# A change to a kernel

A Trainium2 kernel in raw Bass. Each change is traced through the code before it is run; then its result is given, and at the end why.

## The inputs

From the reference program:

~~~python
kernel_name = 'mk_gnn_preln_d1_gnn_r16_14283c'
_drawn_inputs = setup_inputs
def setup_inputs(seed: int=0):
    np.random.seed(seed)
    _w = jnp.asarray
    def _rec_inputs():
        import jax
        import jax.numpy as jnp
        _gk = jax.random.key(seed)
        x = -0.000202 + 1 * jax.random.normal(jax.random.fold_in(_gk, 1), (6250, 128), jnp.float32)
        src = jax.random.randint(jax.random.fold_in(_gk, 2), (200000,), 0, 6250, jnp.int32)
        dst = jnp.minimum((6250 * jax.random.uniform(jax.random.fold_in(_gk, 3), (200000,)) ** 2.0).astype(jnp.int32), 99999)
        _o = jnp.argsort(dst, stable=True)
        src = src[_o]
        dst = dst[_o]
        return (x, src, dst)
    x, src, dst = _rec_inputs()
    def _L0_gnn_setup():
        import jax, jax.numpy as jnp
        import numpy as np
        N = 3125
        E = 50000
        DIN = 128
        H = 256
        DOUT = 128
        NEG_SLOPE = 0.01
        def _lin(key, din, dout):
            return jax.random.normal(key, (din, dout), jnp.float32) * (1.0 / np.sqrt(din))
        def _sage_conv(x, src, dst, Wl, bl, Wr):
            agg = jax.ops.segment_max(x[src], dst, num_segments=x.shape[0])
            agg = jnp.where(jnp.isfinite(agg), agg, 0.0)
            return agg @ Wl + bl + x @ Wr
        key = jax.random.key(seed)
        ks = jax.random.split(key, 10)
        return {'x': jax.random.normal(ks[0], (N, DIN), jnp.float32), 'edge_index': jax.random.randint(ks[1], (2, E), 0, N, dtype=jnp.int64), 'Wl1': _lin(ks[2], DIN, H), 'bl1': jnp.zeros((H,), jnp.float32), 'Wr1': _lin(ks[3], DIN, H), 'Wl2': _lin(ks[4], H, H), 'bl2': jnp.zeros((H,), jnp.float32), 'Wr2': _lin(ks[5], H, H), 'Wl3': _lin(ks[6], H, DOUT), 'bl3': jnp.zeros((DOUT,), jnp.float32), 'Wr3': _lin(ks[7], H, DOUT)}
    _L0_gnn_all = _L0_gnn_setup()
    _L0_gnn_in = {k: v for k, v in _L0_gnn_all.items() if k in ('Wl1', 'bl1', 'Wr1', 'Wl2', 'bl2', 'Wr2', 'Wl3', 'bl3', 'Wr3')}
    del _L0_gnn_all
    return {'x': x, 'src': src, 'dst': dst, 'L0_gnn_Wl1': _L0_gnn_in['Wl1'], 'L0_gnn_bl1': _L0_gnn_in['bl1'], 'L0_gnn_Wr1': _L0_gnn_in['Wr1'], 'L0_gnn_Wl2': _L0_gnn_in['Wl2'], 'L0_gnn_bl2': _L0_gnn_in['bl2'], 'L0_gnn_Wr2': _L0_gnn_in['Wr2'], 'L0_gnn_Wl3': _L0_gnn_in['Wl3'], 'L0_gnn_bl3': _L0_gnn_in['bl3'], 'L0_gnn_Wr3': _L0_gnn_in['Wr3']}
def setup_inputs(seed=0):
    import zlib
    import numpy as np
    out = dict(_drawn_inputs(seed))
    spreads = {'L0_gnn_bl1': (0.0, 0.27), 'L0_gnn_bl2': (0.0, 0.1), 'L0_gnn_bl3': (0.0, 0.285)}
    factors = {}
    for name, (base, spread) in spreads.items():
        noise = np.random.default_rng([zlib.crc32(name.encode()), seed]).standard_normal(out[name].shape)
        drawn = base * np.exp(spread * noise) if base else spread * noise
        out[name] = jnp.asarray(drawn.astype(out[name].dtype))
    for name, factor in factors.items():
        out[name] = (out[name] * factor).astype(out[name].dtype)
    return out
~~~

## The kernel

This version passes the check below. Parts that the changes do not touch are left out, as marked.

~~~python
from contextlib import ExitStack
import concourse.bass as bass
from concourse import mybir
ALU = mybir.AluOpType
ACT = mybir.ActivationFunctionType
AXIS = mybir.AxisListType
F32 = mybir.dt.float32
BF16 = mybir.dt.bfloat16
I32 = mybir.dt.int32
U32 = mybir.dt.uint32
P = 128
BLOCKS = 7
BLOCK_COLS = 8
RING_COLS = BLOCKS * BLOCK_COLS
CHAINS = 4
RUNS = CHAINS * P
BANK = 512
GROUPS = RING_COLS // CHAINS
BLOCK_GROUPS = BLOCK_COLS // CHAINS
TURNS = 2 * GROUPS + 1
STORES = 5
CHUNKS = (6, 11, 12, 12, 8)
ACT_TILES = (4, 8, 9, 8, 4)
POOL_TILES = (2, 3, 3, 4)
VARS_AFTER = (4, 8, 6, 3)
RECIPROCAL_AFTER = 4
DMA = 16
LOWEST = -3.4028234663852886e38
TOP_EXPONENT = 0x7F000000
SLOPE = 0.01
EPS = 1e-5
NO_NODE = 1 << 20
TILE_MASK = 0x7FFFFF80
def gnn_program(nc, x, src, dst, weights, out, nodes):
    NODES, F_IN = x.shape
    RUN = src.shape[1]
    edge_dst = dst[1:1 + src.shape[0] * RUN].rearrange("(r j) -> r j", j=RUN)
    dst_seen = bass.AP(dst.tensor, 0, [[RUN, P], [P * RUN, CHAINS], [1, RUN + 2]])
    COLS = CHAINS * RUN
    TILES = NODES // P
    STEPS = -(-COLS // RING_COLS)
    LAST = COLS - (STEPS - 1) * RING_COLS
    HEAD_STEPS = len(CHUNKS)
    FROM = [sum(CHUNKS[:s]) for s in range(HEAD_STEPS + 1)]
    PAIRS = TILES // 2
    END_TILES = -(-nodes // P)
    PAIR_TILES = [min(2, END_TILES - 2 * q) for q in range(PAIRS)]
# ... lines 48 to 52 left out
    F_MAX = max(max(s) for s in shapes)
    KC_MAX = F_MAX // P
    LATE_BLOCK = BLOCKS - 2
    LATE = LAST - LATE_BLOCK * BLOCK_COLS
    EARLY = COLS - LATE
    EARLY_GROUPS, LATE_GROUPS = EARLY // CHAINS, LATE // CHAINS
    NO_EDGES, EARLY_ROWS = 0, 1
    LATE_ROWS = EARLY_ROWS + P * EARLY
    PATCHED = LATE_ROWS + P * LATE
    LOG_ROWS = PATCHED + RUNS
    SIGNED = STEPS * BLOCKS + 1
    assert TILES % 2 == 0 and PAIRS % STORES == 0 and (BLOCKS - 1) * BLOCK_COLS < LAST
    assert LAST % CHAINS == 0 and KC_MAX * RUNS <= 2 * BANK and CHAINS * F_MAX <= 2 * BANK
    def width(b, last):
        return max(0, min(BLOCK_COLS, LAST - b * BLOCK_COLS)) if last else BLOCK_COLS
    def used_blocks(last):
        return [b for b in range(BLOCKS) if width(b, last)]
    OPENING = [CHAINS if b == LATE_BLOCK else width(b, True) for b in range(BLOCKS)]
    LANDED = [DMA * ((STEPS - 1) * BLOCK_COLS + OPENING[b]) for b in range(BLOCKS)]
    STORES_OF = [width(b, False) // CHAINS for b in range(BLOCKS)]
    LOGGED = [DMA * ((STEPS - 1) * STORES_OF[b] + width(b, True) // CHAINS) for b in range(BLOCKS)]
    tables = [nc.dram_tensor(f"features_{l}", (END_TILES * P, s[0]), F32).ap()
              for l, s in enumerate(shapes)]
    widths = sorted({s[0] for s in shapes})
    logs = {w: nc.dram_tensor(f"running_max_log_{w}", (LOG_ROWS, w), F32).ap() for w in widths}
    with ExitStack() as ctx:
        def sb(name, shape, dt=F32):
            return ctx.enter_context(nc.sbuf_tensor(name, shape, dt))
        def ps(name, shape, dt=F32):
            return ctx.enter_context(nc.psum_tensor(name, shape, dt))
        def sem(name):
            return ctx.enter_context(nc.semaphore(name))
# ... lines 85 to 102 left out
        PICK = CHAINS * 2 * P
# ... lines 104 to 119 left out
        part = sb("part", [P, 2])
        ident = sb("ident", [P, P])
        ones = sb("ones", [P, P])
        highest_fall = sb("highest_fall", [P, 1])
# ... lines 124 to 150 left out
        signs = [sb(f"signs{k}", [P, RUN], BF16) for k in range(2)]
        zeros = sb("zeros", [P, 2 * F_MAX])
        empty_row = sb("empty_row", [1, F_MAX])
        own_edges = sb("own_edges", [P, TILES])
# ... lines 155 to 166 left out
        banks = ps("banks", [P, 8, BANK])
        turn_ps = [banks[:, 0, :], banks[:, 6, :], banks[:, 7, :]]
        mm_ps = [banks[:, 1, :], banks[:, 2, :], banks[:, 3, :]]
        sum_ps = banks[:, 3:5, :].rearrange("p b f -> p (b f)")
        restart_ps = banks[:, 5, 0:RING_COLS]
# ... lines 172 to 178 left out
        dst_loaded, src_loaded, weights_loaded = sem("dst_loaded"), sem("src_loaded"), sem("weights_loaded")
# ... lines 180 to 200 left out
        in_turned, in_copied, own_mm, own_done = (
            sem("in_turned"), sem("in_copied"), sem("own_mm"), sem("own_done"))
# ... lines 203 to 212 left out
        BINS = NODES + 1
        SLOTS = BINS + P
        next_row = nc.dram_tensor("sort_next_row", (SLOTS, 1), F32).ap()
        sorted_src = nc.dram_tensor("sorted_src", (P * COLS, 1), I32).ap()
        sorted_dst = nc.dram_tensor("sorted_dst", (P * COLS, 1), I32).ap()
# ... lines 218 to 232 left out
        LAYERS = len(shapes)
        LOADS = 6
        CONSTS = 16 + 2 * CHAINS
        PREP = 21 + 2 * CHAINS
        ENDS = 12
        KEPT = 1 + LATE_GROUPS
        N_WEIGHTS = 3 * LAYERS * DMA
        CHUNKS_TO = [sum(k for k, _ in shapes[:l]) // P for l in range(LAYERS + 1)]
        PER_OUT = PAIRS // STORES * DMA
        FIRSTS = (STEPS - 1) * BLOCKS + sum(width(b, True) > CHAINS for b in range(BLOCKS))
        def log_block(l, step, b, at, columns):
            w = shapes[l][0]
            if isinstance(step, int) and step == STEPS - 1 and b >= LATE_BLOCK:
                late = logs[w][LATE_ROWS:PATCHED, :].rearrange("(p c) f -> p (c f)", p=P)
                at += (b - LATE_BLOCK) * BLOCK_COLS
                return late[:, at * w:(at + columns) * w]
            early = logs[w][EARLY_ROWS:LATE_ROWS, :].rearrange("(p c) f -> p (c f)", p=P)
            return early[:, bass.ds((step * BLOCKS + b) * (BLOCK_COLS * w) + at * w, columns * w)]
        def run_neighbours(runs):
            own_runs = runs.rearrange("(h p) j -> p h j", p=P)
            pairs = [(prev_last[1:P, :], own_runs[0:P - 1, :, RUN - 1]),
                     (prev_last[0:1, 1:CHAINS], own_runs[P - 1:P, 0:CHAINS - 1, RUN - 1]),
                     (next_first[0:P - 1, :], own_runs[1:P, :, 0]),
                     (next_first[P - 1:P, 0:CHAINS - 1], own_runs[0:1, 1:CHAINS, 0])]
            return pairs
        block = ctx.enter_context(nc.Block())
        @block.gpsimd
        def _(pool):
# ... lines 261 to 300 left out
            with pool.If(pool.value_load(unsorted[0:1, 0:1], min_val=0, max_val=1 << 24)):
# ... lines 302 to 312 left out
                with pool.Fori(0, COLS) as g:
                    sort_group(g, True)
                pool.wait_ge(sort_put[1], DMA * COLS)
                pool.wait_ge(sort_put[2], DMA * COLS)
# ... lines 317 to 325 left out
            for l, (w, _n) in enumerate(shapes):
                def open_layer():
                    if l == 0:
                        pool.wait_ge(h0_stored, DMA * HEAD_STEPS)
                        pool.wait_ge(block_scanned, SIGNED * l + 1)
                    else:
                        for b in reversed(range(STORES)):
                            pool.wait_ge(h_stored[b], PER_OUT * l)
                        pool.wait_ge(block_scanned, SIGNED * l + 1)
                        pool.wait_ge(logged[0], LOGGED[0] * l)
                def gather(i, first, last):
                    for b in used_blocks(last):
# ... lines 338 to 344 left out
                        for u in range(width(b, last)):
# ... lines 346 to 350 left out
                            ).then_inc(late_landed if last and b == LATE_BLOCK and u >= CHAINS else landed[b], DMA)
                gather(0, True, False)
                with pool.Fori(1, STEPS - 1) as i:
                    gather(i, False, False)
                gather(STEPS - 1, False, True)
                pool.wait_ge(prep_done, PREP)
                pool.wait_ge(empty_stored, DMA * len(widths))
# ... lines 358 to 374 left out
        def _(dve):
# ... lines 376 to 382 left out
            dve.memset(empty_row[:, :], LOWEST).then_inc(const_done, 1)
            dve.memset(zeros[:, :], 0.0).then_inc(const_done, 1)
            dve.memset(node_bits[:, 0:1], P - 1).then_inc(const_done, 1)
            dve.memset(node_bits[:, 1:2], TILE_MASK).then_inc(const_done, 1)
# ... lines 387 to 389 left out
            dve.wait_ge(const_done, 10)
            dve.tensor_scalar(ident[:, :], lane[:, 0:P], part[:, 0:1], None, ALU.is_equal).then_inc(const_done, 1)
            dve.tensor_scalar(node[:, 0, :], lane[:, 0:TILES], float(P), part[:, 0:1],
                              ALU.mult, ALU.add).then_inc(const_done, 1)
# ... lines 394 to 402 left out
            def statistics(s):
                dve.wait_ge(x_loaded[s], DMA)
                if s:
                    dve.wait_ge(var_done, FROM[s])
                for k in range(CHUNKS[s]):
                    if s and k == RECIPROCAL_AFTER:
                        normalise(s - 1)
                    dve.bn_stats(stats[:, k, :], x_all[:, FROM[s] + k, :]).then_inc(stats_done, 1)
                dve.wait_ge(stats_done, FROM[s + 1])
                for k in range(CHUNKS[s]):
                    dve.bn_aggr(mean_var[:, FROM[s] + k, :], stats[:, k, :]).then_inc(var_done, 1)
            def normalise(s):
                t = slice(FROM[s], FROM[s + 1])
                dve.wait_ge(std_done, s + 1)
                dve.reciprocal(rstd[:, t], std[:, t]).then_inc(norm_ready, 1)
                dve.wait_ge(norm_ready, 2 * s + 1)
                dve.scalar_tensor_tensor(out=shift[:, t], in0=mean_var[:, t, 0], scalar=-1.0,
                                         in1=rstd[:, t], op0=ALU.mult, op1=ALU.mult).then_inc(norm_ready, 1)
# ... lines 421 to 436 left out
            def stage_first():
                dve.tensor_copy(stage[:, 0:BLOCKS - 1, :].rearrange("p b (j h) -> p (b j) h", h=CHAINS),
                                src_runs.rearrange("p (h j) -> p j h", h=CHAINS)[:, 0:(BLOCKS - 1) * BLOCK_GROUPS, :]
                                ).then_inc(first_staged, 1)
            dve.wait_ge(src_loaded, DMA)
            stage_first()
            def restarts():
                dve.tensor_scalar(restart_turns[:, :, 1:RUN], falls[:, :, 1:RUN], 0.0, LOWEST,
                                  ALU.not_equal, ALU.mult).then_inc(restarted, 1)
# ... lines 446 to 484 left out
            with dve.If(dve.value_load(unsorted[0:1, 0:1], min_val=0, max_val=1 << 24)):
# ... lines 486 to 497 left out
                with dve.Fori(0, COLS) as g:
                    sort_group(g, True)
                dve.wait_ge(sort_done, DMA * (3 + LOADS))
                dve.tensor_tensor(falls, dst_w[:, :, 0:RUN], dst_runs, ALU.subtract).then_inc(sort_bins, 1)
# ... lines 502 to 561 left out
            for h in range(CHAINS):
                dve.tensor_scalar(diag[:, h, :], ident[:, :], passes[:, h:h + 1], None,
                                  ALU.mult).then_inc(pass_diag, 1)
            dve.wait_ge(pass_spread, 1)
            dve.tensor_scalar(pass_row[:, :], carry_ps[:, 0:RUNS],
                              -LOWEST, LOWEST, ALU.mult, ALU.add).then_inc(pass_diag, 1)
            for l, (w, n) in enumerate(shapes):
                kc = w // P
                def group(g):
                    at = g % GROUPS * CHAINS * w
                    return ring[:, at:at + CHAINS * w]
                across = [P, CHAINS, 2 * P]
                def pick_slot(i):
                    return picks[:, bass.ds(i * PICK, PICK)].rearrange("p (h v) -> p h v", h=CHAINS)
                def pick_from(i):
                    dve.tensor_tensor(pick_slot(i), lane_ps.unsqueeze(1).to_broadcast(across),
                                      pick_bounds[:, 0, bass.ds(i * CHAINS, CHAINS)].unsqueeze(2).to_broadcast(across),
                                      ALU.is_ge).then_inc(pick_lower, 1)
                def pick_not_below(i):
                    dve.wait_ge(pick_ready, i + 1)
                    dve.tensor_tensor(not_below[:, :, :], lane_ps.unsqueeze(1).to_broadcast(across),
                                      pick_bounds[:, 1, bass.ds(i * CHAINS, CHAINS)].unsqueeze(2).to_broadcast(across),
                                      ALU.is_ge).then_inc(pick_upper, 1)
                def pick_below(i):
                    dve.wait_ge(pick_lower, i + 1)
                    dve.wait_ge(pick_upper, i + 1)
                    dve.tensor_tensor(pick_slot(i), pick_slot(i), not_below[:, :, :],
                                      ALU.subtract).then_inc(pick_ready, 1)
                def stage_block(i, b, ahead):
                    dve.tensor_copy(stage[:, b, :],
                                    src_t[:, bass.ds((i + ahead) * RING_COLS + b * BLOCK_COLS, BLOCK_COLS)]
                                    ).then_inc(block_scanned, 1)
                def keep_lead(g):
                    dve.wait_ge(lead_kept, KEPT * l + g + 1)
                    dve.copy_predicated(late_lead[:, 0:CHAINS * w].rearrange("p (h f) -> p h f", h=CHAINS),
                                        lead_goes_on[:, g, :].unsqueeze(2).to_broadcast([P, CHAINS, w]),
                                        group(LAST // CHAINS - LATE_GROUPS + g).rearrange("p (h f) -> p h f", h=CHAINS)
                                        ).then_inc(lead_kept, 1)
                def scan_step(i, last, picking):
                    groups = LAST // CHAINS if last else GROUPS
                    for g in range(groups):
                        b, k = divmod(g, BLOCK_GROUPS)
                        carried = TURNS if g == 0 else 0
                        dve.wait_ge(turn, carried + 2 * g)
                        dve.tensor_tensor(
                            sum_ps[:, 0:CHAINS * w].rearrange("p (h f) -> p h f", h=CHAINS),
                            group(g - 1).rearrange("p (h f) -> p h f", h=CHAINS),
                            restart_ps[:, g * CHAINS:(g + 1) * CHAINS].unsqueeze(2).to_broadcast([P, CHAINS, w]),
                            ALU.add).then_inc(turn, 1)
                        if k:
                            dve.sem_inc(group_scanned, 1)
                        if g == groups - 1:
                            dve.wait_ge(turn, 2 * g + 1)
                            nxt = 0 if last else (i + 1) * RING_COLS
                            dve.tensor_copy(restart_ps, restart_all[:, bass.ds(nxt, RING_COLS)]).then_inc(turn, 1)
                        if k == 0:
                            dve.wait_ge(turn, carried + 2 * g + 1)
                            if b == 0:
                                stage_block(i, BLOCKS - 1, 0)
                            elif last:
                                stage_block(0, b - 1, 0)
                            else:
                                stage_block(i, b - 1, 1)
                            if last and g == groups - 1:
                                keep_lead(1)
                            dve.wait_ge(landed[b], i * (DMA * BLOCK_COLS) + (LANDED[b] * l + DMA * OPENING[b] if last else
                                                                               LANDED[b] * l + DMA * BLOCK_COLS))
                        elif last and b == LATE_BLOCK:
                            dve.wait_ge(turn, carried + 2 * g + 1)
                            keep_lead(0)
                            dve.wait_ge(late_landed, DMA * CHAINS * (l + 1))
                        dve.wait_ge(turn, carried + 2 * g + 1)
                        dve.tensor_tensor(group(g), sum_ps[:, 0:CHAINS * w], group(g), ALU.max).then_inc(turn, 1)
                        if g == 0:
                            dve.sem_inc(turn, -TURNS)
                        if picking and k and b == 1:
                            pick_from(i)
                        elif picking and k and b == 2:
                            pick_not_below(i)
                        elif picking and k and b == 3:
                            pick_below(i)
                    if last:
                        dve.wait_ge(turn, 2 * groups + 1)
                        dve.sem_inc(turn, -(2 * groups + 1))
                        dve.sem_inc(block_scanned, 1)
                        keep_lead(LATE_GROUPS - 1)
                def end_rows():
                    dve.wait_ge(below_counted, TILES + 2)
                    dve.wait_ge(run_kept, TILES)
                    of_run, of_chain, first = run_id[:, :, 0], run_id[:, :, 1], run_id[:, :, 2]
                    dve.tensor_tensor(own_edges[:, :], upto[:, :], below[:, :], ALU.subtract).then_inc(ends_step, 1)
                    dve.scalar_tensor_tensor(out=in_run[:, :], in0=of_run, scalar=float(EARLY), in1=of_chain,
                                             op0=ALU.mult, op1=ALU.add).then_inc(ends_step, 1)
                    dve.scalar_tensor_tensor(out=in_patch[:, :], in0=of_run, scalar=float(CHAINS), in1=of_chain,
                                             op0=ALU.mult, op1=ALU.add).then_inc(ends_step, 1)
                    dve.tensor_tensor(leads_run[:, :], first, node[:, 0, :], ALU.is_equal).then_inc(ends_step, 1)
                    dve.tensor_scalar(late_shift[:, :], of_run, float(LATE - EARLY), float((P - 1) * EARLY),
                                      ALU.mult, ALU.add).then_inc(ends_step, 1)
                    dve.wait_ge(ends_step, 5)
                    dve.scalar_tensor_tensor(out=in_run[:, :], in0=upto[:, :], scalar=CHAINS / 2, in1=in_run[:, :],
                                             op0=ALU.mult, op1=ALU.add).then_inc(ends_step, 1)
                    dve.scalar_tensor_tensor(out=late_shift[:, :], in0=upto[:, :],
                                             scalar=2.0 * (EARLY_GROUPS + 1) - RUN - 0.5, in1=late_shift[:, :],
                                             op0=ALU.is_ge, op1=ALU.mult).then_inc(ends_step, 1)
                    dve.wait_ge(ends_step, 7)
                    dve.scalar_tensor_tensor(out=in_run[:, :], in0=in_run[:, :],
                                             scalar=float(COLS // 2 - CHAINS + EARLY_ROWS), in1=late_shift[:, :],
                                             op0=ALU.add, op1=ALU.add).then_inc(ends_step, 1)
                    dve.wait_ge(ends_step, 8)
                    dve.scalar_tensor_tensor(out=in_patch[:, :], in0=in_patch[:, :], scalar=float(PATCHED),
                                             in1=in_run[:, :], op0=ALU.add, op1=ALU.subtract).then_inc(ends_step, 1)
                    dve.wait_ge(ends_step, 9)
                    dve.tensor_tensor(in_patch[:, :], in_patch[:, :], leads_run[:, :], ALU.mult).then_inc(ends_step, 1)
                    dve.wait_ge(ends_step, 10)
                    dve.tensor_tensor(in_run[:, :], in_run[:, :], in_patch[:, :], ALU.add).then_inc(ends_step, 1)
                    dve.wait_ge(ends_step, 11)
                    dve.scalar_tensor_tensor(out=end_row[:, 0:TILES], in0=own_edges[:, :], scalar=0.0,
                                             in1=in_run[:, :], op0=ALU.is_gt, op1=ALU.mult).then_inc(ends_step, 1)
                dve.wait_ge(const_done, CONSTS)
                if l == 0:
                    dve.sem_inc(pick_ready, 1)
                    dve.wait_ge(restart_staged, 1)
                    dve.wait_ge(h0_stored, DMA * HEAD_STEPS)
                dve.memset(group(GROUPS - 1), 0.0).then_inc(turn, TURNS)
                if l == 0:
                    with dve.Fori(0, PAIRS) as i:
                        scan_step(i, False, True)
                    with dve.Fori(PAIRS, STEPS - 1) as i:
                        scan_step(i, False, False)
                    end_rows()
                else:
                    with dve.Fori(0, STEPS - 1) as i:
                        scan_step(i, False, False)
                dve.memset(late_lead[:, :], LOWEST).then_inc(lead_kept, 1)
                scan_step(STEPS - 1, True, False)
                dve.wait_ge(pass_diag, CHAINS + 1)
                for c in range(kc):
                    dve.wait_ge(carry_turned, CHUNKS_TO[l] + c + 1)
                    dve.tensor_tensor_scan(carry_scan[:, c, 1:RUNS + 1], pass_row[:, :],
                                           carry_ps[:, c * RUNS:(c + 1) * RUNS], 0.0,
                                           ALU.add, ALU.max).then_inc(carried_on, 1)
                dve.wait_ge(patch_landed, DMA * CHAINS * (l + 1))
                dve.wait_ge(lead_kept, KEPT * (l + 1))
                dve.tensor_tensor(patch[:, 0:CHAINS * w], patch[:, 0:CHAINS * w], late_lead[:, 0:CHAINS * w],
                                  ALU.max).then_inc(lead_joined, 1)
                dve.wait_ge(lead_joined, l + 1)
                patch_rows = patch[:, 0:CHAINS * w].rearrange("p (h f) -> p h f", h=CHAINS)
                for c in range(kc):
                    dve.wait_ge(incoming_turned, CHUNKS_TO[l] + c + 1)
                    dve.tensor_tensor(patch_rows[:, :, c * P:(c + 1) * P], patch_rows[:, :, c * P:(c + 1) * P],
                                      back_ps[:, c * RUNS:(c + 1) * RUNS].rearrange("p (h f) -> p h f", h=CHAINS),
                                      ALU.max).then_inc(patched, 1)
                def mask(q):
                    b = q % 3
                    dve.wait_ge(agg_turned, PAIRS * l + q + 1)
                    wide = PAIR_TILES[q] * w
                    dve.tensor_scalar(finite[b][:, 0:wide], turn_ps[b][:, 0:wide].bitcast(I32),
                                      TOP_EXPONENT, TOP_EXPONENT, ALU.bitwise_and, ALU.bitwise_xor
                                      ).then_inc(mask_done, 1)
                def guard(q):
                    b = q % 3
                    dve.wait_ge(mask_done, PAIRS * l + q + 1)
                    dve.wait_ge(agg_zeroed, PAIRS * l + 3 + max(0, q - 2))
                    dve.sem_inc(guard_open, 1)
                    wide = PAIR_TILES[q] * w
                    dve.copy_predicated(agg[b][:, 0:wide], finite[b][:, 0:wide], turn_ps[b][:, 0:wide]
                                        ).then_inc(agg_done, 1)
                def add_own(q):
                    b = q % 3
                    dve.wait_ge(z_ready, PAIRS * l + q + 1)
                    wide = PAIR_TILES[q] * n
                    dve.tensor_tensor(z_sum[b][:, 0:wide], mm_ps[b][:, 0:wide],
                                      own[:, q * 2 * n:q * 2 * n + wide], ALU.add).then_inc(sum_done, 1)
                def leaky(q):
                    b = q % 3
                    kept = PER_OUT * l + DMA * (q // STORES)
                    wide = PAIR_TILES[q] * n
                    dve.wait_ge(sum_done, PAIRS * l + q + 1)
                    if l < LAYERS - 1:
                        if kept:
                            dve.wait_ge(h_stored[q % STORES], kept)
                        dve.scalar_tensor_tensor(out=h_out[q % STORES][:, 0:wide], in0=z_sum[b][:, 0:wide],
                                                 scalar=SLOPE, in1=z_sum[b][:, 0:wide],
                                                 op0=ALU.mult, op1=ALU.max).then_inc(h_done, 1)
                    else:
                        dve.scalar_tensor_tensor(out=mm_ps[b][:, 0:wide], in0=z_sum[b][:, 0:wide],
                                                 scalar=SLOPE, in1=z_sum[b][:, 0:wide],
                                                 op0=ALU.mult, op1=ALU.max).then_inc(leaked, 1)
                def residual(q):
                    b = q % 3
                    wide = PAIR_TILES[q] * n
                    dve.wait_ge(leaked, q + 1)
                    dve.wait_ge(h_stored[q % STORES], PER_OUT * l + DMA * (q // STORES))
                    dve.tensor_tensor(h_out[q % STORES][:, 0:wide], mm_ps[b][:, 0:wide],
                                      own[:, TILES * n + q * 2 * n:TILES * n + q * 2 * n + wide],
                                      ALU.add).then_inc(h_done, 1)
                dve.wait_ge(own_done, END_TILES * (l + 1))
                if l == LAYERS - 1:
                    dve.wait_ge(residual_loaded, DMA)
                for q in range(PAIRS + 2):
                    if q < PAIRS:
                        mask(q)
                    if q >= 2:
                        leaky(q - 2)
                    if q < PAIRS:
                        guard(q)
                    if 1 <= q <= PAIRS:
                        add_own(q - 1)
                    if q >= 2 and l == LAYERS - 1:
                        residual(q - 2)
        @block.tensor
        def _(pe):
            pe.sem_inc(below_counted, 2)
            pe.wait_ge(order_checked, 2)
            pe.matmul(back_ps[:, 0:1], ones[:, :], disorder[:, :], start=True, stop=True).then_inc(order_summed, 1)
            pe.wait_ge(pass_diag, CHAINS)
            for h in range(CHAINS):
                mm = pe.matmul(carry_ps[:, h * P:(h + 1) * P], ones[:, :], diag[:, h, :], start=True, stop=True)
            mm.then_inc(pass_spread, 1)
            pe.wait_ge(weights_loaded, N_WEIGHTS)
            pe.wait_ge(pass_diag, CHAINS + 1)
            for l, (w, n) in enumerate(shapes):
                kc = w // P
                def own_turn(j, p):
                    pe.wait_ge(in_loaded[p], j * DMA + DMA * ((PAIRS - p) * l + 1))
                    for c in range(kc):
                        turn = pe.transpose(turn_ps[0][:, c * P:(c + 1) * P],
                                            h_in[p][:, c * P:(c + 1) * P], ident[:, :])
                    turn.then_inc(in_turned, 1)
                def own_project(j, p):
                    pe.wait_ge(in_copied, j * 2 + (END_TILES * l + p + 1))
                    for c in range(kc):
                        pe.matmul(mm_ps[p][:, 0:n], h_turned[p][:, c, :], wr_sb[l][:, c, :],
                                  start=(c == 0), stop=False)
                    pe.matmul(mm_ps[p][:, 0:n], ones[0:1, :], b_sb[l][:, :],
                              start=False, stop=True).then_inc(own_mm, 1)
                def own_pair(j):
                    for p in range(2):
                        own_turn(j, p)
                        own_project(j, p)
                def select_run(i, p):
                    pe.wait_ge(below_counted, i * 2 + (p + 1))
                    for h in range(CHAINS):
                        chosen = picks[:, bass.ds(i * PICK + (h * 2 + p) * P, P)]
                        pe.matmul(sel_ps[p][:, 0:RUN + 3], chosen, dst_low[:, h, :], start=(h == 0), stop=False)
                        mm = pe.matmul(sel_ps[p][:, 0:RUN + 3], chosen, dst_high[:, h, :],
                                       start=False, stop=(h == CHAINS - 1))
                    mm.then_inc(selected, 1)
                def select_pair(i):
                    pe.wait_ge(pick_ready, i + 2)
                    for p in range(2):
                        select_run(i, p)
                with pe.Fori(0, PAIRS - 1) as i:
                    if l == 0:
                        select_pair(i)
                    own_pair(i)
                if l == 0:
                    select_pair(PAIRS - 1)
                own_turn(PAIRS - 1, 0)
                own_project(PAIRS - 1, 0)
                if l == 0:
                    pe.wait_ge(below_counted, TILES + 2)
                pe.wait_ge(block_scanned, SIGNED * (l + 1) + BLOCKS - 1)
                for c in range(kc):
                    for h in range(CHAINS):
                        f = (LAST - CHAINS + h) * w + c * P
                        turn = pe.transpose(carry_ps[:, (c * CHAINS + h) * P:(c * CHAINS + h + 1) * P],
                                            ring[:, f:f + P], ident[:, :])
                    turn.then_inc(carry_turned, 1)
                for c in range(kc):
                    pe.wait_ge(carried_on, CHUNKS_TO[l] + c + 1)
                    for h in range(CHAINS):
                        turn = pe.transpose(back_ps[:, c * RUNS + h * P:c * RUNS + (h + 1) * P],
                                            carry_scan[:, c, h * P:(h + 1) * P], ident[:, :])
                    turn.then_inc(incoming_turned, 1)
                def turn_pair(q):
                    b = q % 3
                    if q >= 3:
                        pe.wait_ge(agg_done, PAIRS * l + q - 2)
                    for t in range(PAIR_TILES[q]):
                        k = 2 * q + t
                        pe.wait_ge(end_landed[k], DMA * (l + 1))
                        for c in range(kc):
                            turn = pe.transpose(turn_ps[b][:, t * w + c * P:t * w + (c + 1) * P],
                                                ring[:, k * w + c * P:k * w + (c + 1) * P], ident[:, :])
                    turn.then_inc(agg_turned, 1)
                def project_pair(q):
                    b = q % 3
                    pe.wait_ge(agg_done, PAIRS * l + q + 1)
                    if q >= 3:
                        pe.wait_ge(h_done, PAIRS * l + q - 2)
                    for t in range(PAIR_TILES[q]):
                        for c in range(kc):
                            mm = pe.matmul(mm_ps[b][:, t * n:(t + 1) * n],
                                           agg[b][:, t * w + c * P:t * w + (c + 1) * P],
                                           wl_sb[l][:, c, :], start=(c == 0), stop=(c == kc - 1))
                    mm.then_inc(z_ready, 1)
                pe.wait_ge(own_done, END_TILES * (l + 1))
                if l == 0:
                    pe.wait_ge(ends_step, ENDS)
                turn_pair(0)
                for q in range(1, PAIRS):
                    turn_pair(q)
                    project_pair(q - 1)
                project_pair(PAIRS - 1)
        @block.scalar
        def _(act):
            def deviation(s):
                t = slice(FROM[s], FROM[s + 1])
                act.wait_ge(var_done, FROM[s + 1])
                nc.scalar.activation(std[:, t], mean_var[:, t, 1], ACT.Sqrt, bias=eps[:, 0:1]).then_inc(std_done, 1)
            act.wait_ge(const_done, 1)
            nc.scalar.activation(warm[:, :], eps[:, :], ACT.Sqrt).then_inc(act_ready, 1)
            act.wait_ge(act_ready, 1)
            deviation(0)
            for s in range(HEAD_STEPS):
                act.wait_ge(norm_ready, 2 * (s + 1))
                for k in range(ACT_TILES[s]):
                    if s < HEAD_STEPS - 1 and k == VARS_AFTER[s]:
                        deviation(s + 1)
                    t = FROM[s] + k
                    nc.scalar.activation(h0_all[:, t, :], x_all[:, t, :], ACT.Relu, bias=shift[:, t:t + 1],
                                         scale=rstd[:, t:t + 1]).then_inc(h0_done, 1)
                if s < HEAD_STEPS - 1 and VARS_AFTER[s] == ACT_TILES[s]:
                    deviation(s + 1)
            act.wait_ge(const_done, CONSTS)
            act.sem_inc(upto_counted, 1)
            act.wait_ge(pass_diag, CHAINS + 1)
            for b in range(3):
                nc.scalar.activation(agg[b][:, :], zeros[:, :], ACT.Copy).then_inc(agg_zeroed, 1)
            for l, (w, n) in enumerate(shapes):
                if l == 0:
                    act.wait_ge(h0_stored, DMA * HEAD_STEPS)
                else:
                    for b in range(STORES):
                        act.wait_ge(h_stored[b], PER_OUT * l)
                if l == LAYERS - 1:
                    act.dma_start(own[:, TILES * n:TILES * (n + F_IN)].rearrange("p (t f) -> p t f", f=F_IN),
                                  x.rearrange("(t p) f -> p t f", p=P)).then_inc(residual_loaded, DMA)
                def load(tile, p):
                    act.dma_start(h_in[p][:, 0:w], tables[l][bass.ds(tile * P, P), :]).then_inc(in_loaded[p], DMA)
                def keep_turned(j, p, more):
                    act.wait_ge(in_turned, j * 2 + (END_TILES * l + p + 1))
                    nc.scalar.activation(h_turned[p][:, :, :].rearrange("p c m -> p (c m)")[:, 0:w],
                                         turn_ps[0][:, 0:w], ACT.Copy).then_inc(in_copied, 1)
                    if more:
                        load(j * 2 + (p + 2), p)
                def keep_own(j, p):
                    act.wait_ge(own_mm, j * 2 + (END_TILES * l + p + 1))
                    act.wait_ge(weights_loaded, N_WEIGHTS)
                    nc.scalar.activation(own[:, bass.ds(j * (2 * n) + p * n, n)], mm_ps[p][:, 0:n],
                                         ACT.Copy).then_inc(own_done, 1)
                def count_run(j, p):
                    act.wait_ge(selected, j * 2 + (p + 1))
                    act.wait_ge(upto_counted, j * 2 + (p + 1))
                    nc.scalar.activation(signs[0][:, :], sel_ps[p][:, 0:RUN], ACT.Sign,
                                         bias=node[:, 1, bass.ds(j * 2 + p, 1)], scale=-1.0,
                                         accum_out=upto[:, bass.ds(j * 2 + p, 1)]).then_inc(upto_counted, 1)
                    nc.scalar.activation(run_id[:, bass.ds(j * 2 + p, 1), :].rearrange("p a b -> p (a b)"),
                                         sel_ps[p][:, RUN:RUN + 3], ACT.Copy).then_inc(run_kept, 1)
                    act.wait_ge(below_counted, j * 2 + (p + 2))
                    nc.scalar.activation(signs[1][:, :], sel_ps[p][:, 0:RUN], ACT.Sign,
                                         bias=node[:, 2, bass.ds(j * 2 + p, 1)], scale=-1.0,
                                         accum_out=below[:, bass.ds(j * 2 + p, 1)]).then_inc(below_counted, 1)
                def keep_pair(j, loads):
                    if l == 0:
                        for p in range(2):
                            count_run(j, p)
                    for p in range(PAIR_TILES[j] if isinstance(j, int) else 2):
                        keep_turned(j, p, p < loads)
                        keep_own(j, p)
                load(0, 0)
                load(1, 1)
                with act.Fori(0, PAIRS - 2) as j:
                    keep_pair(j, 2)
                keep_pair(PAIRS - 2, PAIR_TILES[-1])
                keep_pair(PAIRS - 1, 0)
                for q in range(PAIRS):
                    b = q % 3
                    act.wait_ge(z_ready, PAIRS * l + q + 1)
                    nc.scalar.activation(agg[b][:, :], zeros[:, :], ACT.Copy).then_inc(agg_zeroed, 1)
        @block.sync
        def _(sp):
            x_rows = x.rearrange("(t p) f -> p t f", p=P)
            h0_rows = tables[0].rearrange("(t p) f -> p t f", p=P)
            def load_x(s):
                t = slice(FROM[s], FROM[s + 1])
                sp.dma_start(x_all[:, t, :], x_rows[:, t, :]).then_inc(x_loaded[s], DMA)
            for s in range(3):
                load_x(s)
            sp.dma_start(dst_w, dst_seen).then_inc(dst_loaded, DMA)
            for s in range(3, HEAD_STEPS):
                load_x(s)
            sp.dma_start(src_runs.rearrange("p (h j) -> p h j", h=CHAINS),
                         src.rearrange("(h p) j -> p h j", p=P)).then_inc(src_loaded, DMA)
            for s in range(HEAD_STEPS):
                t = slice(FROM[s], FROM[s + 1])
                sp.wait_ge(h0_done, sum(ACT_TILES[:s + 1]))
                if s == HEAD_STEPS - 1:
                    sp.wait_ge(h0_last_done, 1)
                else:
                    sp.wait_ge(h0_rest_done, s + 1)
                sp.dma_start(h0_rows[:, t, :], h0_all[:, t, :]).then_inc(h0_stored, DMA)
            for l, (wl, bl, wr) in enumerate(weights):
                sp.dma_start(wr_sb[l][:, :, :], wr.rearrange("(c p) n -> p c n", p=P)).then_inc(weights_loaded, DMA)
                sp.dma_start(wl_sb[l][:, :, :], wl.rearrange("(c p) n -> p c n", p=P)).then_inc(weights_loaded, DMA)
                sp.dma_start(b_sb[l][:, :], bl.rearrange("(a n) -> a n", a=1)).then_inc(weights_loaded, DMA)
            sp.wait_ge(const_done, CONSTS)
            for w in widths:
                sp.dma_start(logs[w][NO_EDGES:EARLY_ROWS, :], empty_row[:, 0:w]).then_inc(empty_stored, DMA)
            for l, (w, n) in enumerate(shapes):
                def log_step(i, last):
                    for b in used_blocks(last):
                        c, columns = b * BLOCK_COLS, width(b, last)
                        if columns > CHAINS:
                            sp.wait_ge(group_scanned, i * BLOCKS + (FIRSTS * l + b + 1))
                            sp.dma_start(log_block(l, i, b, 0, CHAINS), ring[:, c * w:(c + CHAINS) * w]
                                         ).then_inc(logged[b], DMA)
                        sp.wait_ge(block_scanned, i * BLOCKS + (SIGNED * l + BLOCKS + b + 1))
                        at = columns - CHAINS
                        sp.dma_start(log_block(l, i, b, at, CHAINS), ring[:, (c + at) * w:(c + columns) * w]
                                     ).then_inc(logged[b], DMA)
                with sp.Fori(0, STEPS - 1) as i:
                    log_step(i, False)
                log_step(STEPS - 1, True)
                sp.wait_ge(patched, CHUNKS_TO[l + 1])
                sp.dma_start(logs[w][PATCHED:LOG_ROWS, :].rearrange("(p h) f -> p (h f)", p=P),
                             patch[:, 0:CHAINS * w]).then_inc(patch_stored, DMA)
                made = tables[l + 1] if l < LAYERS - 1 else out
                for q in range(PAIRS):
                    sp.wait_ge(h_done, PAIRS * l + q + 1)
                    tiles = PAIR_TILES[q]
                    rows = made[q * 2 * P:(q * 2 + tiles) * P, :]
                    sp.dma_start(rows.rearrange("(t p) f -> p t f", p=P),
                                 h_out[q % STORES][:, 0:tiles * n].rearrange("p (t f) -> p t f", f=n)
                                 ).then_inc(h_stored[q % STORES], DMA)
            for b in range(STORES):
                sp.wait_ge(h_stored[b], PER_OUT * LAYERS)
def kernel(**inputs):
    import numpy as np
    import concourse.bacc as bacc
    from concourse.bass_utils import run_bass_kernel_spmd
    x = np.ascontiguousarray(inputs["x"])
    nodes, features = x.shape
    edges = inputs["src"].shape[0]
    rows = -(-nodes // (2 * P)) * 2 * P
    runs = CHAINS * P
    run = -(-edges // (4 * P)) * 4 // CHAINS
    def filled(a, size, fill):
        whole = np.full(size, fill, a.dtype)
        whole[:a.shape[0]] = a
        return whole.reshape(runs, -1)
    x_rows = np.zeros((rows, features), x.dtype)
    x_rows[:nodes] = x
    arrays = {
        "x": x_rows,
        "src": filled(np.asarray(inputs["src"]), runs * run, 0),
        "dst": np.concatenate([[-1], filled(np.asarray(inputs["dst"]), runs * run, NO_NODE).ravel(), [1 << 24]]
                              ).astype(np.int32),
    }
    layers = [f"L0_gnn_{part}{l}" for l in (1, 2, 3) for part in ("Wl", "bl", "Wr")]
    for name in layers:
        arrays[name] = np.ascontiguousarray(inputs[name])
    nc = bacc.Bacc("TRN2", target_bir_lowering=False, num_devices=1)
    given = {
        name: nc.dram_tensor(name, a.shape, mybir.dt.from_np(a.dtype), kind="ExternalInput").ap()
        for name, a in arrays.items()
    }
    out = nc.dram_tensor("out", (-(-nodes // P) * P, arrays["L0_gnn_Wl3"].shape[1]), F32, kind="ExternalOutput").ap()
    weights = [tuple(given[name] for name in layers[3 * l:3 * l + 3]) for l in range(3)]
    gnn_program(nc, given["x"], given["src"], given["dst"], weights, out, nodes)
    r = run_bass_kernel_spmd(nc, [arrays], core_ids=[0])
    return r.results[0]["out"][:nodes]
~~~

## The check

Each version is built for the chip and then run in the instruction-level simulator with its race detector on. The run must end, and the outputs must be finite and agree with the reference within bounds. A version can fail by a data race, a semaphore race, a deadlock, NaN or inf, wrong values, a read of memory that it has not written, or a refusal by the build. The simulator fills memory that was never written with NaN and refuses most reads of bytes that still belong to an earlier tile. The race detector takes semaphore waits and drains, with what follows from them, as order. Queue order serves between TensorE's matmuls and transposes, except in the row-tile case below; on another engine it does not order a compute instruction's write after an earlier compute instruction's read, whatever the distance. It also counts as data races, when nothing orders them, two engines on one PSUM bank and 32-partition quadrant, reads included; two matmuls from different row tiles of one tiling mode into one bank and quadrant; and two Pool instructions in which different Q7 cores both read or both write the same 16 partitions, the cores being counted from each operand's start partition. A wait on an engine's compute instruction covers its earlier compute instructions. Most reads of SBUF or PSUM bytes last written under another tensor's name are refused, padding included.

## Change 1, to the kernel above

~~~diff
--- before.py
+++ after.py
@@ -771,6 +771,9 @@
                         residual(q - 2)
         @block.tensor
         def _(pe):
+            def keep_busy(times):
+                for _ in range(times):
+                    pe.matmul(mm_ps[0][:, :], ident[:, :], zeros[:, :], start=True, stop=True)
             pe.sem_inc(below_counted, 2)
             pe.wait_ge(order_checked, 2)
             pe.matmul(back_ps[:, 0:1], ones[:, :], disorder[:, :], start=True, stop=True).then_inc(order_summed, 1)
@@ -834,6 +837,7 @@
                         turn = pe.transpose(back_ps[:, c * RUNS + h * P:c * RUNS + (h + 1) * P],
                                             carry_scan[:, c, h * P:(h + 1) * P], ident[:, :])
                     turn.then_inc(incoming_turned, 1)
+                keep_busy(12)
                 def turn_pair(q):
                     b = q % 3
                     if q >= 3:
~~~

### Trace

1. Hunk 1 defines `keep_busy(times)` in the tensor program. Each trip is one matmul into `mm_ps[0][:, :]` (all of `banks[:, 1, :]`, 512 fp32 columns, 128 partitions) from `ident` and `zeros`, with start and stop set and no semaphore. Hunk 2 calls `keep_busy(12)` once per layer, after the `back_ps` transposes and before `turn_pair` is defined. No semaphore value, tag or allocation changes.

2. Are the operands legal? `ident` is [128, 128] fp32. `zeros` is `[P, 2 * F_MAX]`; H is 256, so F_MAX = 256 and the moving operand is [128, 512]. The output is 512 fp32 = 2048 bytes, one bank, within the limit of one bank per matmul that the Trainium skill states. The build has nothing to object to in these shapes.

3. Are the operands written first? DVE does `dve.memset(zeros[:, :], 0.0)` and builds `ident` before the `diag` products that increment `pass_diag`. PE passes `pe.wait_ge(pass_diag, CHAINS + 1)` before the layer loop, and a wait on an engine's compute instruction covers its earlier compute instructions. Both are ready; the products are finite zeros.

4. Can the zeros reach a result? The next matmul meant for bank 1 is `project_pair(0)`, whose first chunk has `start=(c == 0)`. It replaces the zeros, so the values that follow are unaffected by the new writes themselves. Nothing increments or waits differently, so the counts also stay whole and no deadlock comes from the call.

5. Who still reads bank 1 when the call runs? END_TILES = ceil(6250 / 128) = 49, TILES = 50, PAIRS = 25, and PAIR_TILES[24] = 1. In layer 0, own loops run j = 0 to 23 on tiles 0 to 47; then `own_project(PAIRS - 1, 0)` puts tile 48 into `mm_ps[0]` and raises `own_mm` to 49. ACT empties it in `keep_own(24, 0)`: `act.wait_ge(own_mm, 49)`, then a Copy that reads `mm_ps[0][:, 0:n]` and increments `own_done` to 49. Question: does PE know of that read before the first new matmul?

6. PE's waits between the last `own_project` and the call, layer 0:
 - `pe.wait_ge(below_counted, TILES + 2)`, 52: PE adds 2 and ACT adds 50, the last from `count_run(24, 1)`. In `keep_pair(24, 0)` both count_run calls precede `keep_turned` and `keep_own`, so this covers only ACT work before the read.
 - `pe.wait_ge(block_scanned, SIGNED * (l + 1) + BLOCKS - 1)`: increments come from DVE staging and scanning.
 - `pe.wait_ge(carried_on, CHUNKS_TO[l] + c + 1)`: increments from DVE's `tensor_tensor_scan`.

7. Could DVE carry the order indirectly? In the layer loop before `carried_on`, DVE waits on `const_done`, `restart_staged`, `h0_stored`, `turn`, `landed`, `late_landed`, `lead_kept`, `pick_ready`, `pick_lower`, `pick_upper`, `carry_turned` and `pass_diag`, and in `end_rows` on `ends_step`, `below_counted` and `run_kept`. The last two are raised by ACT in `count_run`, again before `keep_own(24, 0)`. DVE's own `dve.wait_ge(own_done, END_TILES * (l + 1))` comes later, after the patch rows. The sync log waits on the scan counters. Part of `gather` is left out, so nothing is taken from it; no printed line there names `own_done`.

8. Where does PE meet `own_done`? At `pe.wait_ge(own_done, END_TILES * (l + 1))`, which stands after the definitions of `turn_pair` and `project_pair`, below the new call. For layer 0 it asks for 49, exactly the copy of step 5. The twelve matmuls are issued ahead of it. Layers 1 and 2 (targets 98 and 147) have the same arrangement, without even the `below_counted` wait.

9. Does anything else excuse the pair? PE writes all quadrants of bank 1 and ACT reads columns 0 to n-1 there, n = 256 in layer 0. That is a write after a read across engines on the same bytes, and also two engines on one bank and quadrant; the Trainium skill says hardware does not arbitrate this and that it must be guarded by semaphore. ACT normally finishes the copy long before the scan ends, but elapsed time is not an order to the detector.

10. Other neighbours: PE order serves against the earlier `own_project` matmuls. The banks of `carry_ps` and `back_ps` are in left-out lines; if `back_ps` held bank 1 a second clash with DVE would arise, but that cannot be read here.

11. Ranking: the unordered write of bank 1 against `keep_own(24, 0)` is first met in layer 0 and rests on printed waits, regardless of schedule. Values, operands and counts show no fault. The forecast is a data race on `mm_ps[0]`, a PSUM bank conflict included.

Verdict before the run: it fails with a data race (chance of passing: 6 in 100).

### Result

The version failed with a data race.

~~~text
PsumBankConflict: PSUM bank conflict (core 0): PE WRITE(banks) and the earlier Activation READ(banks) both use PSUM bank 1, partitions 0-31, and nothing orders them: the earlier instruction is Activation instruction #339 and engine PE is only synchronized with Activation instructions through #338.
Prior Instruction I-6059 : ACT Activation wait:S[weights_loaded]>=144 out=[dt.float32@own_set+12288:[[12800, 128], [1, 256]]] in=[dt.float32@banks_set+512:[[4096, 128], [1, 256]], 0, 1, 0] func=ActivationFunctionType.Copy  update:S[own_done]++1
Current Instruction I-4845 :  PE Matmult out=[dt.float32@banks_set+512:[[4096, 128], [1, 512]]] in=[dt.float32@zeros_set:[[512, 128], [1, 512]], dt.float32@ident_set:[[128, 128], [1, 128]]] start_tensor_calc=True stop_tensor_calc=True tile_size=(128, 128) tile_position=(0, 0) 
~~~

## Trying a fix

Step 8 found it. PE is synchronized with Activation only through #338; unordered #339 is the copy of `mm_ps[0]` that increments `own_done`. The `own_done` wait must precede `keep_busy(12)`. Moving it suffices: `turn_pair(0)` still follows it, and the dummy matmuls still run before that turn.

~~~diff
--- before.py
+++ after.py
@@ -838,4 +838,5 @@
                                             carry_scan[:, c, h * P:(h + 1) * P], ident[:, :])
                     turn.then_inc(incoming_turned, 1)
+                pe.wait_ge(own_done, END_TILES * (l + 1))
                 keep_busy(12)
                 def turn_pair(q):
@@ -861,5 +862,4 @@
                                            wl_sb[l][:, c, :], start=(c == 0), stop=(c == kc - 1))
                     mm.then_inc(z_ready, 1)
-                pe.wait_ge(own_done, END_TILES * (l + 1))
                 if l == 0:
                     pe.wait_ge(ends_step, ENDS)
~~~

The targets 49, 98 and 147 cover the last `keep_own` of each layer. It needs only `own_mm`, already raised, so no deadlock follows. `back_ps` in bank 1 is unlikely: its transposes precede the call with no more order after that copy, and the original kernel passed. Later `project_pair(0)` follows in queue order and restarts the bank. The remaining risk is a left-out alias of bank 1, which weighs little. Chance of passing: 93 in 100.

The patched version passed the check.

The run confirms that waiting on `own_done` before `keep_busy(12)` closes the reported pair; it was not run on a chip. The patch cures the fault and keeps all twelve matmuls. "It needs only `own_mm`" is false: `keep_own` also waits on `weights_loaded`, which PE has itself awaited by then. What the forecast says of `back_ps` is inference, its line being left out.

## Why change 1 failed

Two engines on one PSUM bank and 32-partition quadrant need an order between them. The Trainium skill's PSUM page says that hardware does not arbitrate such a pair: it raises `PSUM_COLLISION`, and reads may return wrong data. A run on a chip would be harmed in this way if the two overlapped in time (not run). Before the change, the bank's next writer, `project_pair(0)`, stood below the `own_done` wait.

The trace in hindsight. The trace's forecast was right. Steps 5 and 8 decided it, and both hold: `keep_own(24, 0)` reads bank 1, and the `own_done` wait stands below the call.

Step 10 left open whether `back_ps` holds bank 1, since that line is left out. The patched version's pass makes that unlikely: no printed PE wait orders the twelve matmuls after DVE's `back_ps` reads, and no conflict was reported. Step 4 looks only at the next matmul, so its answer that the zeros reach no result is too strong: were the copy in `keep_own(24, 0)` to run after a dummy matmul, it would carry zeros into `own` for tile 48, and `add_own` would add them.

To carry over. When a matmul is inserted that writes a PSUM bank and quadrant another engine empties, find that engine's last read before it and check that PE is ordered after that read, by a wait on its semaphore or through other waits, before the inserted write and not a few lines after.
